# Language-model block: embedding, attention, bidirectional selective scan, low-rank feed-forward

A Trainium2 kernel in raw Bass, and a series of changes to it. Each change is traced through the code, then its result is given.

The kernel embeds tokens, projects them, runs softmax attention, then a forward and a reversed selective scan, and ends with a low-rank feed-forward stage; stages pass most data through DRAM scratch. In `mamba`, 16 steps (two directions, two batches, four chunks of 512) each run 64 tiles. While step s is scanned, the tensor engine fills the two `ps_a` banks with the fills numbered for step s + 1 in the slots of `PE_FROM`, and the scalar and vector engines empty them in the slots of `ACT_AT` and `DVE_AT`. For each tile the scalar engine makes `da`, the vector engine scans into `hs`, GPSIMD multiplies by C into `g`, and the tensor engine transposes and sums into `ps_y`. Counting semaphores order the engines: `number` and `takes` turn a fill into a count of `filled` or `taken`, and small rings are guarded by `h_ok`, `g_ok` and `bu_ps`.

## The inputs

The reference program's inputs, by name, type and shape:

~~~text
x: int32 [2, 2048]
L0_tok_emb: float32 [8000, 256]
L0_tok_wq: float32 [256, 256]
L0_tok_bq: float32 [256]
L0_tok_wk: float32 [256, 256]
L0_tok_bk: float32 [256]
L0_tok_wv: float32 [256, 256]
L0_tok_bv: float32 [256]
L0_tok_wo: float32 [256, 256]
L0_tok_bo: float32 [256]
L0_attn_f_in_w: float32 [1024, 256]
L0_attn_f_conv_w: float32 [512, 4]
L0_attn_f_conv_b: float32 [512]
L0_attn_f_xproj_w: float32 [48, 512]
L0_attn_f_dt_w: float32 [512, 16]
L0_attn_f_dt_b: float32 [512]
L0_attn_f_A_log: float32 [512, 16]
L0_attn_f_D: float32 [512]
L0_attn_f_out_w: float32 [256, 512]
L0_attn_b_in_w: float32 [1024, 256]
L0_attn_b_conv_w: float32 [512, 4]
L0_attn_b_conv_b: float32 [512]
L0_attn_b_xproj_w: float32 [48, 512]
L0_attn_b_dt_w: float32 [512, 16]
L0_attn_b_dt_b: float32 [512]
L0_attn_b_A_log: float32 [512, 16]
L0_attn_b_D: float32 [512]
L0_attn_b_out_w: float32 [256, 512]
L0_ffn_U1: float32 [256, 64]
L0_ffn_V1: float32 [64, 1024]
L0_ffn_b1: float32 [1024]
L0_ffn_U2: float32 [1024, 64]
L0_ffn_V2: float32 [64, 256]
L0_ffn_b2: float32 [256]
~~~

## The kernel

This version passes the check below. Parts that the changes do not touch are left out, as marked.

~~~python
import concourse.bass as bass
from concourse import mybir
from contextlib import ExitStack, contextmanager
import numpy as np
FP32 = mybir.dt.float32
BF16 = mybir.dt.bfloat16
I32 = mybir.dt.int32
U32 = mybir.dt.uint32
ALU = mybir.AluOpType
ACT = mybir.ActivationFunctionType
AX = mybir.AxisListType
P = 128
B, S, D = 2, 2048, 256
T = B * S
VOCAB = 8000
H, DK = 16, 16
HG = 4
G = B * H // HG
PARTS = 3
Q_PART = [0, 0, 1, 1, 0, 2, 1]
K_PART = [0, 1, 0, 1, 2, 0, 2]
KQ = DK * len(Q_PART)
KQM = KQ + PARTS
CH = 512
NC = S // CH
NT = S // P
KD = D // P
VW = 32
LN_EPS = 1e-5
DI, DS, DC, R = 512, 16, 4, 16
ND = DI // P
X_DT, X_B, X_C = 0, 32, 64
XPW = X_C + DS
FF, RK = 1024, 64
TWO_BF16_ONES = float(np.array([0x3F803F80], np.uint32).view(np.float32)[0])
ONE = 1
@contextmanager
def semaphores(nc):
    taken = []
    def sem(name, start=ONE):
        taken.append(nc.alloc_semaphore(name=name))
        if start:
            nc.sync.sem_inc(taken[-1], start)
        return taken[-1]
# ... lines 45 to 47 left out
def identity(pool, tile, cleared, done):
    pool.memset(tile, 0.0).then_inc(cleared, 1)
    pool.wait_ge(cleared, ONE + 1)
    pool.affine_select(out=tile, in_=tile, compare_op=ALU.not_equal, fill=1.0, base=0,
                       pattern=[[-1, tile.shape[1]]], channel_multiplier=1).then_inc(done, 1)
def embed_and_project(nc, sem, x, emb, weights, biases, q_scr, k_scr, v_all):
    with ExitStack() as ctx:
        def sb(name, shape, dt):
            return ctx.enter_context(nc.sbuf_tensor(name, shape, dt))
        def pb(name, shape, dt):
            return ctx.enter_context(nc.psum_tensor(name, shape, dt))
# ... lines 59 to 62 left out
        NI = T // P
# ... lines 64 to 89 left out
        def chunks(eng):
            with eng.Fori(0, B) as b:
                with eng.Fori(0, NC // 2) as j:
                    for buf in range(2):
                        yield b, j * 2 + buf, b * NC + j * 2 + buf, buf
        with nc.Block() as block:
            @block.sync
            def _(sp):
# ... lines 98 to 100 left out
                for bc, src in zip(b_col, biases):
                    sp.dma_start(bc[:, :], src.rearrange("(k p) -> p k", p=P),
                                 allow_slow_non_contiguous=True).then_inc(w_in, 16)
                sp.dma_start(bv_row[:, :], biases[2].partition_broadcast(P)).then_inc(w_in, 16)
                for b, c, n, buf in chunks(sp):
# ... lines 106 to 127 left out
            def _(pe):
                pe.wait_ge(ident_ok, ONE + 1)
                pe.wait_ge(ids_step, ONE + 4)
                nc.tensor.transpose(ps_t[:, 0, 0:NI], ids_f[:, 3], ident[0:NI, 0:NI]).then_inc(ids_col, 1)
                pe.wait_ge(ids_ok, ONE + 1)
                pe.wait_ge(w_in, ONE + 96)
# ... lines 134 to 160 left out
            def _(act):
                act.wait_ge(w_in, ONE + 96)
                for b, c, n, buf in chunks(act):
                    act.wait_ge(ht_ps, ONE + n + 1)
                    nc.scalar.activation(hT[:, buf], ps_t[:, :, :], ACT.Copy).then_inc(ht_ok, 1)
                    for a in range(2):
                        act.wait_ge(mm_done[a], ONE + n + 1)
# ... lines 168 to 172 left out
            def _(dve):
                dve.wait_ge(ids_in, ONE + 16)
                nc.vector.tensor_copy(ids_f[:, 0], ids_i[:, :]).then_inc(ids_step, 1)
                dve.wait_ge(ids_step, ONE + 1)
                nc.vector.tensor_scalar(ids_f[:, 1], ids_f[:, 0], 0.0, float(VOCAB), ALU.is_lt, ALU.mult).then_inc(ids_step, 1)
                dve.wait_ge(ids_step, ONE + 2)
                nc.vector.tensor_tensor(ids_f[:, 2], ids_f[:, 0], ids_f[:, 1], ALU.add).then_inc(ids_step, 1)
# ... lines 180 to 206 left out
def weight_transposes(nc, sem, sb, ident, banks, dirs, win_scr, xp_scr, dtw_scr, ow_scr):
# ... lines 208 to 218 left out
    for z in range(2):
        for m in range(2 * DI // P):
            for k in range(KD):
                blocks.append((win[:, z, m, k * P:(k + 1) * P], P, P,
                               [(win_t[:, z, k, m * P:(m + 1) * P], 0, P)]))
        for k in range(ND):
            cols = slice(k * P, (k + 1) * P)
            blocks.append((xp[:, z, cols], R + 2 * DS, P,
                           [(xp_t[:, z, k, X_DT:X_DT + R], 0, R), (xp_t[:, z, k, X_B:X_B + DS], R, R + DS),
                            (xp_t[:, z, k, X_C:X_C + DS], R + DS, R + 2 * DS)]))
            blocks.append((dtw[:, z, k], P, R, [(dtw_t[:, z, cols], 0, P)]))
            for m in range(KD):
                blocks.append((ow[:, z, m, cols], P, P, [(ow_t[:, z, k, m * P:(m + 1) * P], 0, P)]))
    def load(eng):
        for z, w in enumerate(dirs):
            eng.dma_start(win[:, z], w["in_w"].rearrange("(m p) k -> p m k", p=P)).then_inc(loaded, 16)
            eng.dma_start(xp[:, z], w["xproj_w"]).then_inc(loaded, 16)
            eng.dma_start(dtw[:, z], w["dt_w"].rearrange("(k p) r -> p k r", p=P)).then_inc(loaded, 16)
            eng.dma_start(ow[:, z], w["out_w"].rearrange("(m p) k -> p m k", p=P)).then_inc(loaded, 16)
    def clear():
        nc.gpsimd.memset(xp_t[:, :, :, :], 0.0).then_inc(pads_ok, 1)
    def transpose(pe, i):
        src, rows, cols, _ = blocks[i]
        if i == 0:
            pe.wait_ge(loaded, ONE + 8 * 16)
        if i >= len(banks):
            pe.wait_ge(copied, ONE + i - len(banks) + 1)
        nc.tensor.transpose(banks[i % len(banks)][0:cols, 0:rows], src, ident[0:rows, 0:rows]).then_inc(transposed, 1)
    def copy(act, i):
        _, rows, cols, dsts = blocks[i]
# ... lines 249 to 254 left out
    def store(eng):
        eng.wait_ge(copied, ONE + len(blocks))
        for z in range(2):
            eng.dma_start(win_scr[z].rearrange("(k p) m -> p k m", p=P), win_t[:, z]).then_inc(stored, 16)
            eng.dma_start(xp_scr[z], xp_t[:, z]).then_inc(stored, 16)
            eng.dma_start(dtw_scr[z], dtw_t[:, z]).then_inc(stored, 16)
            eng.dma_start(ow_scr[z], ow_t[:, z]).then_inc(stored, 16)
    return load, clear, transpose, copy, store, len(blocks), copied, stored
def attention(nc, sem, q_scr, k_scr, v_all, o_scr, weights):
    with ExitStack() as ctx:
        def sb(name, shape, dt):
            return ctx.enter_context(nc.sbuf_tensor(name, shape, dt))
        def pb(name, shape, dt):
            return ctx.enter_context(nc.psum_tensor(name, shape, dt))
# ... lines 269 to 274 left out
        NM = HG * NC
# ... lines 276 to 302 left out
        BLK = NM * NC
        AHEAD = 2
        NEG = 15
        ITEMS = BLK + 1
        def item(i):
            return i if i < NEG else i + 1
        def bank(i):
            return ps_m[:, item(i) % 3]
        ps_n = ps_m[0:PARTS * NM, NEG % 3].bitcast(BF16)[:, 0:P]
        def groups(eng, body):
            with eng.Fori(0, (G - 2) // 2) as i:
                for buf in range(2):
                    body(i * 2 + buf, buf, False)
            body(G - 2, 0, False)
            body(G - 1, 1, True)
        def groups_first(eng, body):
            body(0, 0, True, False)
            with eng.Fori(0, (G - 2) // 2) as i:
                body(i * 2 + 1, 1, False, False)
                body(i * 2 + 2, 0, False, False)
            body(G - 1, 1, False, True)
        with nc.Block() as block:
            @block.sync
            def _(sp):
                def load(g, buf, heads=range(HG), parts=range(len(Q_PART))):
                    for h in heads:
                        for stack, scr, part in ((k_st, k_scr, K_PART), (q_st, q_scr, Q_PART)):
                            src = scr.rearrange("a b (g h d) s -> a (b g) h d s", h=HG, d=DK)
                            for i in parts:
# ... lines 332 to 334 left out
                                if stack is k_st:
                                    sp.dma_start(dst[:, h], rows).then_inc(loaded[buf][h], 16)
                                else:
                                    sp.dma_start(dst[:, :, h], rows.rearrange("d (c s) -> d c s", s=CH)
# ... lines 339 to 354 left out
                def store_out(g, c):
                    sp.wait_ge(o_copied, ONE + g * NC + c + 1)
                    for h in range(HG):
                        sp.dma_start(o_scr[bass.ds(g, 1), h, :, bass.ds(c * CH, CH)].rearrange("g r s -> (g r) s"),
                                     o_sb[h * VW:h * VW + DK + 1, :]).then_inc(o_stored, 16)
# ... lines 360 to 373 left out
            def _(pool):
# ... lines 375 to 379 left out
                pool.wait_ge(a_ident_ok, ONE + 1)
                nc.gpsimd.tensor_copy(ident32[:, :], ident[:, :]).then_inc(ident32_ok, 1)
                w_clear()
                def stage_v(g, buf):
                    pool.nop(nofuse=True)
                    nc.gpsimd.tensor_copy(
                        v_st[:, buf, :, :, 0:DK],
                        v_all.rearrange("p b g t (h d) -> p (b g) t h d", d=DK)[:, bass.ds(g, 1)]
                        .rearrange("p g t h d -> p (g t) h d")).then_inc(v_staged, 1)
# ... lines 389 to 413 left out
            def _(pe):
                def max_blocks(m, buf, c, first, end, loads=None):
                    for i in range(first, end):
                        h, st, tc = i // 16, i // 4 % 4, i % 4
# ... lines 418 to 428 left out
                        nc.tensor.matmul(bank(i), q_st[0:KQ, buf, bass.ds(c, 1), h, st * P:(st + 1) * P].rearrange("p c n -> p (c n)"),
                                         k_st[0:KQ, buf, h, tc * CH:(tc + 1) * CH],
                                         start=True, stop=True).then_inc(m_scored, 1)
                def transpose_neg(m, read):
                    pe.wait_ge(neg_split, ONE + m + 1)
                    pe.wait_ge(m_maxed, ONE + read)
                    pe.nop(nofuse=True)
                    nc.tensor.transpose(ps_n, neg_parts[:, :, :].rearrange("p a m -> p (a m)"),
                                        ident[:, :]).then_inc(neg_ps, 1)
                def values(buf, t):
                    for h in range(HG):
                        last = nc.tensor.matmul(ps_o[h * VW:(h + 1) * VW, :], v_st[:, buf, t, h],
                                                probs[:, t % 2, h], start=t == 0, stop=t == NT - 1)
                    last.then_inc(pv_done, 1)
# ... lines 443 to 477 left out
                PER_BLOCK = 2
                W_BLOCKS = w_count // PER_BLOCK
# ... lines 480 to 506 left out
            def _(act):
                def copy_neg(m):
                    act.wait_ge(neg_ps, ONE + m + 1)
                    act.wait_ge(neg_in, ONE + 16 * PARTS * m)
                    nc.scalar.activation(neg_rows[:, :], ps_n, ACT.Copy).then_inc(neg_t, 1)
                def copy_out(e):
                    act.wait_ge(pv_done, ONE + NT * e)
                    act.wait_ge(o_stored, ONE + 16 * HG * (e - 1))
                    nc.scalar.activation(o_sb[:, :], ps_o[:, :], ACT.Copy).then_inc(o_copied, 1)
# ... lines 516 to 533 left out
                copy_neg(0)
                def body(g, buf, first, last):
                    chunk(g, 0, first, True)
                    with act.Fori(1, NC - 1 if last else NC) as c:
                        chunk(g, c, False, True)
                    if last:
                        chunk(g, NC - 1, False, False)
# ... lines 541 to 544 left out
            def _(dve):
                def maxima(m):
                    for i in range(BLK):
                        dve.wait_ge(m_scored, ONE + m * BLK + i + 1)
                        if i == 0:
                            dve.wait_ge(neg_ok, ONE + m)
                        nc.vector.reduce_max(mx[:, i // NC, i % NC:i % NC + 1], bank(i), AX.X).then_inc(m_maxed, 1)
                    dve.wait_ge(m_maxed, ONE + m * BLK + BLK + 2)
                    dve.wait_ge(neg_split, ONE + m)
                    nc.vector.reduce_max(neg[:, :], mx[:, :, :], AX.X, negate=True).then_inc(neg_ok, 1)
                for buf in range(2):
                    nc.vector.memset(k_st[96:128, buf].rearrange("p h s -> p (h s)").bitcast(FP32),
# ... lines 557 to 576 left out
def batch_chunks(eng):
    with eng.Fori(0, B) as b:
        with eng.Fori(0, NC // 2) as j:
            for buf in range(2):
                yield b, j * 2 + buf, b * NC + j * 2 + buf, buf
# ... lines 582 to 592 left out
def attention_out(nc, sem, o_scr, inv_scr, wo, bo, h_scr, xn_scr):
    with ExitStack() as ctx:
        def sb(name, shape, dt):
            return ctx.enter_context(nc.sbuf_tensor(name, shape, dt))
        def pb(name, shape, dt):
            return ctx.enter_context(nc.psum_tensor(name, shape, dt))
# ... lines 599 to 622 left out
        with nc.Block() as block:
# ... lines 624 to 642 left out
            def _(pool):
                identity(nc.gpsimd, ident[:, :], cleared, ident_ok)
                nc.gpsimd.memset(eps[:, :], LN_EPS).then_inc(eps_ok, 1)
# ... lines 646 to 667 left out
            def _(act):
# ... lines 669 to 673 left out
                for q in range(NC):
                    act.dma_start(inv_scr[:, q * CH:(q + 1) * CH], sums[q * rows:(q + 1) * rows, :]).then_inc(inv_stored, 16)
                act.wait_ge(eps_ok, ONE + 1)
                for b, c, n, buf in batch_chunks(act):
# ... lines 678 to 680 left out
                    act.wait_ge(x_stored[buf], ONE + (n - buf) * 8)
                    nc.scalar.activation(xt[:, buf], ps_t[:, buf], ACT.Copy).then_inc(t_ok, 1)
                    act.dma_start(h_scr[bass.ds(n * 4, 4)].rearrange("t p d -> p t d"), h[:, buf]).then_inc(h_stored[buf], 16)
                    act.wait_ge(t_ok, ONE + n + 1)
# ... lines 685 to 690 left out
            def _(dve):
                def scale(n, buf):
                    dve.wait_ge(in_ok[buf], ONE + (n - buf) * 32 + 64)
                    dve.wait_ge(h_ps, ONE + n - buf)
                    nc.vector.tensor_tensor(o_n[:, buf], o_in[:, buf], inv[:, buf], ALU.mult).then_inc(on_ok, 1)
                def norm(n, buf):
                    dve.wait_ge(h_ps, ONE + n + 1)
# ... lines 698 to 707 left out
NX = 2
NA = 2
TILES = ND * DS
NTB = CH // P
NDA, NHS, NG, NBU = 5, 8, 4, 3
LAG = 4
CQ = 2
CAP = 20.0
def mamba(nc, sem, dirs, win_scr, xp_scr, dtw_scr, xn_scr, y_scr, c_scr):
    with ExitStack() as ctx:
        def sb(name, shape, dt):
            return ctx.enter_context(nc.sbuf_tensor("m_" + name, shape, dt))
        def pb(name, shape, dt):
            return ctx.enter_context(nc.psum_tensor("m_" + name, shape, dt))
        def s_(name):
            return sem("m_" + name, 0)
        STEPS = 2 * B * NC
        LAST = STEPS * TILES
        def where(s):
            z, b, p = s // (B * NC), s // NC % B, s % NC
            return z, b, p, (NC - 1 - p if z else p)
        ident = sb("ident", [P, P], FP32)
        win = sb("win", [P, KD, 2 * DI], FP32)
        wxp = sb("wxp", [P, 2, ND, XPW], FP32)
        wdt = sb("wdt", [R, 2, DI], FP32)
        conv_w = sb("conv_w", [P, 2, ND, DC], FP32)
        cols = sb("cols", [P, 2, 3, ND], FP32)
        a_cur = sb("a_cur", [P, 2, ND, DS], FP32)
        taps = sb("taps", [P, 2, ND, DC, P], FP32)
        skips = sb("skips", [P, 2, ND, P], FP32)
        xn = sb("xn", [P, 2, KD, CH], FP32)
        xh = sb("xh", [P, ND, CH], FP32)
        halo = sb("halo", [P, ND, DC - 1], FP32)
        xc = sb("xc", [P, 2, ND, CH], FP32)
        zs = sb("zs", [P, 2, NTB, DI], FP32)
        ysb = sb("ysb", [P, ND, CH], FP32)
# ... lines 744 to 761 left out
        z_ok, x_ok, delta_ok, du_ok = s_("z_ok"), s_("x_ok"), s_("delta_ok"), s_("du_ok")
        capped, e_ok, ln_ok, halo_ok = s_("capped"), s_("e_ok"), s_("ln_ok"), s_("halo_ok")
        c_out, c_in = s_("c_out"), [s_("c_in0"), s_("c_in1")]
        bt_ok, da_ok, bu_ps, h_ok, carry_ok = s_("bt_ok"), s_("da_ok"), s_("bu_ps"), s_("h_ok"), s_("carry_ok")
        g_ok, summed, y_ok = s_("g_ok"), s_("summed"), s_("y_ok")
        stored = s_("stored")
        XH, CONV, YT, PROJ, BT, DELTA, Z, DUT = 0, 4, 8, 12, 13, 14, 18, 22
        FILLS = 26
        sequence = [*range(XH, YT), *range(PROJ, Z), *range(YT, PROJ), Z, *range(DUT, DUT + NTB), *range(Z + 1, DUT)]
        order = [(u, j) for u in range(STEPS + 2) for j in sequence
                 if (2 <= u if YT <= j < PROJ else u < STEPS)]
        by_act = [(u, j) for u, j in order if not (CONV <= j < YT or DELTA <= j < Z)]
        number = {x: f for f, x in enumerate(order)}
        takes = {x: f + 1 for f, x in enumerate(by_act)}
        def evacuated(eng, f):
# ... lines 777 to 779 left out
            elif DELTA <= j < Z:
                eng.wait_ge(delta_ok, u * ND + j - DELTA + 1)
            else:
                eng.wait_ge(taken, takes[u, j])
        parts = {j: KD if j < CONV or Z <= j < DUT else DC if j < YT else ND if j == PROJ else 1 for j in sequence}
        PE_FROM = {0: XH, 2: XH + 1, 4: XH + 2, 6: XH + 3,
                   8: CONV, 12: CONV + 1, 16: CONV + 2, 20: CONV + 3,
                   28: PROJ, 33: BT, 34: DELTA, 35: DELTA + 1, 40: DELTA + 2, 41: DELTA + 3,
                   44: YT, 45: YT + 1, 46: YT + 2, 47: YT + 3, 48: Z,
                   50: DUT, 51: DUT + 1, 52: DUT + 2, 53: DUT + 3, 54: Z + 1, 56: Z + 2, 58: Z + 3}
        PE_AT = {k + part: (j, part) for k, j in PE_FROM.items() for part in range(parts[j])}
        SKIP_AT = 5
        SILU, SOFTPLUS = FILLS, FILLS + 1
        ACT_AT = {5: XH, 7: XH + 1, 9: XH + 2, 11: XH + 3,
                  27: SILU, 35: PROJ, 37: BT, 39: SOFTPLUS, 45: SOFTPLUS + 1,
                  48: YT, 49: YT + 1, 50: YT + 2, 51: YT + 3, 53: Z,
                  54: DUT, 55: DUT + 1, 56: DUT + 2, 57: DUT + 3, 59: Z + 1, 61: Z + 2, 63: Z + 3}
        JOIN = FILLS
        DVE_AT = {11: CONV, 15: CONV + 1, 19: CONV + 2, 23: CONV + 3,
                  34: DELTA, 35: DELTA + 1, 37: JOIN, 38: JOIN + 1,
                  40: DELTA + 2, 41: DELTA + 3, 43: JOIN + 2, 44: JOIN + 3}
        DU_AT = 44
        GATE_AT = 2
        with nc.Block() as block:
            @block.sync
            def _(sp):
                def load_xn(s):
                    z, b, p, c = where(s)
                    if s >= 2:
                        sp.wait_ge(filled, number[s - 2, Z + NTB - 1] + 1)
                    sp.dma_start(xn[:, s % 2], xn_scr[b, :, c * CH:(c + 1) * CH].rearrange("(k p) s -> p k s", p=P)
                                 ).then_inc(xn_in[s % 2], 16)
                def load_win(z):
                    if z:
                        sp.wait_ge(filled, number[STEPS // 2 - 1, Z + NTB - 1] + 1)
                    for half in range(2):
                        sp.dma_start(win[:, :, half * DI:(half + 1) * DI],
                                     win_scr[z][:, half * DI:(half + 1) * DI].rearrange("(k p) m -> p k m", p=P)).then_inc(win_in, 16)
                def store_c(s):
                    sp.wait_ge(taken, takes[s, PROJ])
                    sp.dma_start(c_scr[s % 2], proj[X_C:X_C + DS, s % 2]).then_inc(c_out, 16)
                def load_c(s, h):
                    n = s * (DS // CQ) + h
                    if n >= 2:
                        sp.wait_ge(g_ok, (n - 1) * CQ * ND)
                    if h == 0:
                        sp.wait_ge(c_out, 16 * (s + 1))
                    sp.dma_start(cb[:, n % 2], c_scr[s % 2, h * CQ:(h + 1) * CQ].partition_broadcast(P)).then_inc(c_in[n % 2], 16)
                def store_y(s):
                    z, b, p, c = where(s)
                    sp.wait_ge(taken, takes[s + 2, YT + ND - 1])
                    sp.dma_start(y_scr[z][b, :, c * CH:(c + 1) * CH].rearrange("(k p) s -> p k s", p=P), ysb[:, :]).then_inc(stored, 16)
                load_xn(0)
                load_win(0)
                for z, w in enumerate(dirs):
                    sp.dma_start(conv_w[:, z], w["conv_w"].rearrange("(k p) c -> p k c", p=P)).then_inc(w_in, 16)
                    for i, name in enumerate(("conv_b", "dt_b", "D")):
                        sp.dma_start(cols[:, z, i], w[name].rearrange("(k p) -> p k", p=P),
                                     allow_slow_non_contiguous=True).then_inc(w_in, 16)
                    sp.dma_start(a_cur[:, z], w["A_log"].rearrange("(k p) n -> p k n", p=P)).then_inc(w_in, 16)
                    sp.dma_start(wxp[:, z], xp_scr[z]).then_inc(w_in, 16)
                    sp.dma_start(wdt[:, z], dtw_scr[z]).then_inc(w_in, 16)
                load_xn(1)
                store_c(0)
                load_c(0, 0)
                for s in range(STEPS):
                    load_c(s, 1)
                    if s + 2 < STEPS:
# ... lines 848 to 861 left out
            def _(pool):
                identity(nc.gpsimd, ident[:, :], cleared, ident_ok)
                def make_du(s):
                    pool.wait_ge(delta_ok, (s + 1) * ND)
                    pool.wait_ge(x_ok, s + 1)
                    if s:
                        pool.wait_ge(filled, number[s - 1, DUT + NTB - 1] + 1)
                    for dt in range(ND):
                        last = nc.gpsimd.tensor_tensor(du[:, dt], delta[:, s % 2, dt], xc[:, s % 2, dt], ALU.mult)
                    last.then_inc(du_ok, 1)
                make_du(0)
                for t in range(LAST):
# ... lines 874 to 880 left out
                    pool.wait_ge(h_ok, t + 1)
                    nc.gpsimd.tensor_tensor(g[:, t % NG], hs[:, t % NHS], cb[:, quarter % 2, n % CQ], ALU.mult).then_inc(g_ok, 1)
                    if k == DU_AT and s + 1 < STEPS:
                        make_du(s + 1)
            @block.tensor
            def _(pe):
                def fill(s, j, part):
                    z, b, p, c = where(s if s < STEPS else 0)
                    q, f = s % 2, number[s, j]
                    bank = ps_a[:, f % NA]
                    first, final = part == 0, part == parts[j] - 1
                    if f >= NA and first:
                        evacuated(pe, f - NA)
                    if j < CONV:
                        if j == XH and first:
                            pe.wait_ge(xn_in[q], 16 * (s // 2 + 1))
                            pe.wait_ge(win_in, 16 * 2 * (z + 1))
                        last = nc.tensor.matmul(bank, win[:, part, j * P:(j + 1) * P], xn[:, q, part], start=first, stop=final)
                    elif Z <= j < DUT:
                        tb = j - Z
                        last = nc.tensor.matmul(bank, xn[:, q, part, tb * P:(tb + 1) * P], win[:, part, DI:2 * DI], start=first, stop=final)
                    elif YT <= j < PROJ:
                        dt = j - YT
                        if dt == 0:
                            pe.wait_ge(y_ok, (s - 1) * ND)
                        for tb in range(NTB):
                            last = nc.tensor.transpose(bank[:, tb * P:(tb + 1) * P], zs[:, q, tb, dt * P:(dt + 1) * P], ident[:, :])
                    elif j < YT:
                        dt = j - CONV
                        if dt == 0 and first:
                            pe.wait_ge(taps_ok, 2 * z + 1)
                            pe.wait_ge(taken, takes[s, XH + ND - 1])
                        back = part
                        here, there = (slice(0, CH - back), slice(back, CH)) if z else (slice(back, CH), slice(0, CH - back))
                        last = nc.tensor.matmul(bank[:, here], taps[:, z, dt, DC - 1 - back], xh[:, dt, there],
                                                start=first, stop=final and p == 0)
                        for tap in range(DC - 1 if p and final else 0):
                            back = DC - 1 - tap
                            here, there = (slice(CH - back, CH), slice(0, back)) if z else (slice(0, back), slice(DC - 1 - back, DC - 1))
                            last = nc.tensor.matmul(bank[:, here], taps[:, z, dt, tap], halo[:, dt, there],
                                                    start=False, stop=tap == DC - 2)
                    elif j == PROJ:
                        if first:
                            pe.wait_ge(x_ok, s + 1)
                        last = nc.tensor.matmul(bank[0:XPW], wxp[:, z, part], xc[:, q, part], start=first, stop=final)
                    elif j == BT:
                        pe.wait_ge(taken, takes[s, PROJ])
                        for tb in range(NTB):
                            last = nc.tensor.transpose(bank[:, tb * DS:(tb + 1) * DS], proj[X_B:X_B + DS, q, tb * P:(tb + 1) * P],
                                                       ident[X_B:X_B + DS, X_B:X_B + DS])
                    elif j < Z:
                        dt = j - DELTA
                        last = nc.tensor.matmul(bank, wdt[:, z, dt * P:(dt + 1) * P], proj[X_DT:X_DT + R, q], start=True, stop=True)
                    else:
                        tb = j - DUT
                        if tb == 0:
                            pe.wait_ge(du_ok, s + 1)
                        for dt in range(ND):
                            last = nc.tensor.transpose(bank[:, dt * P:(dt + 1) * P], du[:, dt, tb * P:(tb + 1) * P], ident[:, :])
                    if final:
                        last.then_inc(filled, 1)
                def inject(t):
                    s, k = divmod(t, TILES)
                    n, i = divmod(k, ND)
                    pe.wait_ge(bt_ok, (s * DS + n + 1) * NTB)
                    if t >= NX:
                        pe.wait_ge(h_ok, t - NX + 1)
# ... lines 948 to 951 left out
                def add(t):
                    s, k = divmod(t, TILES)
                    n, i = divmod(k, ND)
                    if n == 0 and s:
                        pe.wait_ge(y_ok, (s - 1) * ND + i + 1)
                    pe.wait_ge(g_ok, t + 1)
                    for tb in range(NTB):
                        last = nc.tensor.matmul(ps_y[:, i, tb * P:(tb + 1) * P], g[:, t % NG, tb * P:(tb + 1) * P], ident[:, :],
                                                is_transpose=True, start=n == 0 and tb == 0,
                                                stop=n == DS - 1 and tb == NTB - 1)
                    last.then_inc(summed, 1)
                    if n == SKIP_AT:
                        for tb in range(NTB):
                            nc.tensor.matmul(ps_y[:, i, tb * P:(tb + 1) * P], xc[:, s % 2, i, tb * P:(tb + 1) * P], skips[:, where(s)[0], i],
                                             start=False, stop=False)
                pe.wait_ge(w_in, 16 * 14)
                pe.wait_ge(ident_ok, ONE + 1)
                pe.wait_ge(taps_ok, 2)
                for j in sequence:
                    if (0, j) in number:
                        for part in range(parts[j]):
                            fill(0, j, part)
                for t in range(LAST + LAG):
                    s, k = divmod(t, TILES)
                    if t < LAST:
                        inject(t)
                    if t >= LAG:
                        add(t - LAG)
                    if t < LAST and k in PE_AT and (s + 1, PE_AT[k][0]) in number:
                        fill(s + 1, *PE_AT[k])
                for j in range(YT, PROJ):
                    fill(STEPS + 1, j, 0)
            @block.scalar
            def _(act):
                def take(s, j):
                    z, b, p, c = where(s if s < STEPS else 0)
                    q, f = s % 2, number[s, j]
                    bank = ps_a[:, f % NA]
                    if j == XH and s:
                        act.wait_ge(filled, number[s - 1, CONV + ND - 1] + 1)
                        if p:
                            act.wait_ge(taken, takes[s - 1, XH + ND - 1])
                            nc.scalar.activation(halo[:, :, :], xh[:, :, 0:DC - 1] if z else xh[:, :, CH - (DC - 1):CH], ACT.Copy
                                                 ).then_inc(halo_ok, 1)
                            act.wait_ge(halo_ok, s // NC * (NC - 1) + p)
                    act.wait_ge(filled, f + 1)
                    if j < CONV:
                        nc.scalar.activation(xh[:, j], bank, ACT.Copy).then_inc(taken, 1)
                    elif j < PROJ:
                        if j == YT and s > 2:
                            act.wait_ge(stored, 16 * (s - 2))
                        nc.scalar.activation(ysb[:, j - YT], bank, ACT.Copy).then_inc(taken, 1)
                    elif j == PROJ:
                        if s >= 2:
                            act.wait_ge(c_out, 16 * (s - 1))
                        nc.scalar.activation(proj[:, q], bank[0:XPW], ACT.Copy).then_inc(taken, 1)
                    elif j == BT:
                        nc.scalar.activation(bt[:, q].rearrange("p t n -> p (t n)"), bank[:, 0:NTB * DS], ACT.Copy).then_inc(taken, 1)
                    elif j < DUT:
                        nc.scalar.activation(zs[:, q, j - Z], bank, ACT.Copy).then_inc(taken, 1)
                    else:
                        nc.scalar.activation(dut[:, q, j - DUT], bank, ACT.Copy).then_inc(taken, 1)
                def silu_x(s):
                    act.wait_ge(conved, (s + 1) * ND)
                    nc.scalar.activation(xc[:, s % 2], xc[:, s % 2], ACT.Silu).then_inc(x_ok, 1)
                def silu_z(s):
                    act.wait_ge(taken, takes[s, Z + NTB - 1])
                    nc.scalar.activation(zs[:, s % 2], zs[:, s % 2], ACT.Silu).then_inc(z_ok, 1)
                def softplus(s, half):
                    dts = slice(half * 2, half * 2 + 2)
                    act.wait_ge(capped, s * ND + half * 2 + 2)
                    nc.scalar.activation(delta[:, s % 2, dts], delta[:, s % 2, dts], ACT.Exp).then_inc(e_ok, 1)
                    act.wait_ge(e_ok, s * 2 + half + 1)
                    nc.scalar.activation(delta[:, s % 2, dts], delta[:, s % 2, dts], ACT.Ln, bias=1.0).then_inc(ln_ok, 1)
                def stage_a(s, j):
                    if j == SILU:
                        if s < STEPS:
                            silu_x(s)
                        if s:
                            silu_z(s - 1)
                        nc.scalar.preload_act_table_set("natural_log_exp_and_others")
                    elif j >= SOFTPLUS:
                        if s < STEPS:
                            softplus(s, j - SOFTPLUS)
                    elif (s, j) in number:
                        take(s, j)
                act.wait_ge(w_in, 16 * 14)
                nc.scalar.activation(a_cur[:, :], a_cur[:, :], ACT.Exp).then_inc(a_exp, 1)
                act.wait_ge(a_exp, 1)
                nc.scalar.activation(a_cur[:, :], a_cur[:, :], ACT.Copy, scale=-1.0).then_inc(a_ok, 1)
                for k in sorted(ACT_AT):
                    stage_a(0, ACT_AT[k])
                def turn(m, tb):
                    s, n = divmod(m, DS)
                    if n == 0:
                        act.wait_ge(taken, takes[s, DUT + tb])
                    if m >= NBU:
                        act.wait_ge(bu_ps, (m - NBU + 1) * ND)
                    nc.scalar.activation(bu[:, m % NBU, tb], dut[:, s % 2, tb], ACT.Copy, scale=bt[:, s % 2, tb, n:n + 1]).then_inc(bt_ok, 1)
                act.wait_ge(a_ok, 1)
                for tb in range(NTB):
                    turn(0, tb)
                for t in range(LAST):
# ... lines 1055 to 1058 left out
                        act.wait_ge(delta_ok, (s + 1) * ND)
                    if s * DS + n + 1 < STEPS * DS:
                        turn(s * DS + n + 1, i)
                    if t >= NDA:
                        act.wait_ge(h_ok, t - NDA + 1)
                    nc.scalar.activation(da[:, t % NDA], delta[:, q, i], ACT.Exp, scale=a_cur[:, z, i, n:n + 1]).then_inc(da_ok, 1)
                    if k in ACT_AT:
                        stage_a(s + 1, ACT_AT[k])
                for j in range(YT, PROJ):
                    take(STEPS + 1, j)
            @block.vector
            def _(dve):
                def take_conv(s, j):
# ... lines 1072 to 1085 left out
                def join(s, dt):
                    q, f = s % 2, number[s, DELTA + dt]
                    dve.wait_ge(ln_ok, s * 2 + dt // 2 + 1)
                    nc.vector.scalar_tensor_tensor(out=delta[:, q, dt], in0=ps_a[:, f % NA], scalar=cols[:, where(s)[0], 1, dt:dt + 1],
                                                   in1=delta[:, q, dt], op0=ALU.add, op1=ALU.max).then_inc(delta_ok, 1)
                def stage_a(s, j):
                    if j >= JOIN:
                        join(s, j - JOIN)
                    elif j >= DELTA:
                        cap(s, j - DELTA)
                    else:
                        take_conv(s, j)
                def gate(s, i):
                    dve.wait_ge(z_ok, s + 1)
                    dve.wait_ge(summed, s * TILES + (DS - 1) * ND + i + 1)
                    gated = zs[:, s % 2, :, i * P:(i + 1) * P]
                    nc.vector.tensor_tensor(gated, ps_y[:, i].rearrange("p (t d) -> p t d", d=P), gated, ALU.mult).then_inc(y_ok, 1)
                dve.wait_ge(w_in, 16 * 14)
                dve.wait_ge(ident_ok, ONE + 1)
                for z in range(2):
                    for dt in range(ND):
                        for tap in range(DC):
                            last = nc.vector.tensor_scalar(taps[:, z, dt, tap], ident[:, :], conv_w[:, z, dt, tap:tap + 1], None, ALU.mult)
                    last.then_inc(taps_ok, 1)
                    for dt in range(ND):
                        last = nc.vector.tensor_scalar(skips[:, z, dt], ident[:, :], cols[:, z, 2, dt:dt + 1], None, ALU.mult)
                    last.then_inc(taps_ok, 1)
                for k in sorted(DVE_AT):
                    stage_a(0, DVE_AT[k])
                for t in range(LAST):
                    s, k = divmod(t, TILES)
                    z, b, p, c = where(s)
# ... lines 1118 to 1122 left out
                    if p and i == 0:
                        dve.wait_ge(carry_ok, (s // NC * (NC - 1) + p - 1) * DS + n + 1)
                    dve.wait_ge(da_ok, t + 1)
                    dve.wait_ge(bu_ps, t + 1)
                    nc.vector.tensor_tensor_scan(hs[:, t % NHS, rev], da[:, t % NDA, rev], ps_x[:, t % NX, rev],
                                                 carry[:, n, i:i + 1] if p else 0.0, ALU.mult, ALU.add).then_inc(h_ok, 1)
                    if i == ND - 1 and p < NC - 1:
                        first = t % NHS - (ND - 1)
                        dve.wait_ge(h_ok, t + 1)
                        nc.vector.reduce_max(carry[:, n, :], hs[:, first:first + ND, end:end + 1], AX.X).then_inc(carry_ok, 1)
                    if s and k in range(GATE_AT, GATE_AT + ND):
                        gate(s - 1, k - GATE_AT)
# ... lines 1135 to 1138 left out
def mamba_out_and_ffn(nc, sem, y_scr, ow_scr, h_scr, u1, v1, b1, u2, v2, b2, out):
    NF = FF // P
    NY = 2 * DI // P
    NCH = T // CH
    with ExitStack() as ctx:
        def sb(name, shape, dt):
            return ctx.enter_context(nc.sbuf_tensor("ffn_" + name, shape, dt))
        def pb(name, shape, dt):
            return ctx.enter_context(nc.psum_tensor("ffn_" + name, shape, dt))
# ... lines 1148 to 1170 left out
        ps_pq = pb("ps_pq", [RK, CH], FP32)
        def s_(name, start=ONE):
            return sem("ffn_" + name, start)
        w_in, cleared, ident_ok, eps_ok = s_("w_in"), s_("cleared"), s_("ident_ok"), s_("eps_ok")
# ... lines 1175 to 1182 left out
        def chunks(eng, body):
            with eng.Fori(0, NCH // 2 - 1) as i:
                for buf in range(2):
                    body(2 * i + buf, buf, False)
            body(NCH - 2, 0, False)
            body(NCH - 1, 1, True)
        with nc.Block() as block:
# ... lines 1190 to 1202 left out
            def _(pool):
                identity(nc.gpsimd, ident[:, :], cleared, ident_ok)
                nc.gpsimd.memset(eps[:, :], LN_EPS).then_inc(eps_ok, 1)
# ... lines 1206 to 1232 left out
                    def down(k):
                        pe.wait_ge(g_ok, ONE + n * NF + k + 3)
                        return nc.tensor.matmul(ps_pq[:, :], wu2[:, k], hid[:, buf, k], start=k == 0, stop=k == NF - 1)
# ... lines 1236 to 1257 left out
            def _(act):
                def root(n):
                    act.wait_ge(mv_ok, ONE + n + 1)
                    nc.scalar.activation(std[:, :], mv[:, :, 1], ACT.Sqrt, bias=eps[:, :]).then_inc(std_ok, 1)
                def copy_t(n):
                    act.wait_ge(t_ps, ONE + n + 1)
                    nc.scalar.activation(xt[:, :, :], ps_t[:, :, :], ACT.Copy).then_inc(t_ok, 1)
                def body(n, buf, last_chunk):
                    act.wait_ge(p_ps, ONE + n + 1)
                    nc.scalar.activation(pt[:, :], ps_pq[:, :], ACT.Copy).then_inc(p_ok, 1)
                    for m in range(NF):
                        if m == ROOT_AT and not last_chunk:
# ... lines 1270 to 1273 left out
                    act.wait_ge(q_ps, ONE + n + 1)
                    nc.scalar.activation(qt[:, :], ps_pq[:, :], ACT.Copy).then_inc(q_ok, 1)
                    if not last_chunk:
                        copy_t(n + 1)
                    act.wait_ge(res_ok, ONE + n + 1)
                    act.dma_start(out[bass.ds(n * 4, 4)].rearrange("t p d -> p t d"), res[:, buf]).then_inc(stored[buf], 16)
                ROOT_AT = 3
                act.dma_start(bias2[:, :], b2.partition_broadcast(P)).then_inc(w_in, 16)
                act.dma_start(wu1[:, :, :], u1.rearrange("(k p) r -> p k r", p=P)).then_inc(w_in, 16)
                act.dma_start(bias1[:, :], b1.rearrange("(k p) -> p k", p=P), allow_slow_non_contiguous=True).then_inc(w_in, 16)
                act.dma_start(wv1[:, :], v1).then_inc(w_in, 16)
                act.dma_start(wu2[:, :, :], u2.rearrange("(k p) r -> p k r", p=P)).then_inc(w_in, 16)
# ... lines 1286 to 1305 left out
                def finish(n, buf):
                    dve.wait_ge(hb_ok, ONE + n + 1)
                    dve.wait_ge(o_ps, ONE + n + 1)
                    nc.vector.tensor_tensor(res[:, buf], ps_h[:, :, :], res[:, buf], ALU.add).then_inc(res_ok, 1)
                def body(n, buf, last_chunk):
                    if not last_chunk:
                        norm(n + 1, 1 - buf)
                    finish(n, buf)
# ... lines 1314 to 1316 left out
def lm_tower(nc, a, out):
    def scratch(name, shape, dt):
        return nc.dram_tensor(name, shape, dt, kind="Internal").ap()
# ... lines 1320 to 1333 left out
    with nc.sbuf_tensor("v_all", [P, B, H // HG, NT, HG * DK], FP32) as v_all:
# ... lines 1335 to 1347 left out
def kernel(**inputs):
# ... lines 1349 to 1352 left out
    for name, value in inputs.items():
        value = np.ascontiguousarray(value)
        arrays[f"in_{name}_dram"] = value
        args[name] = nc.dram_tensor(f"in_{name}_dram", value.shape, mybir.dt.from_np(value.dtype), kind="ExternalInput").ap()
    out = nc.dram_tensor("out_0_dram", (B, S, D), FP32, kind="ExternalOutput").ap()
# ... lines 1358 to 1361 left out
~~~

## The check

Each version is built for the chip and then run in the instruction-level simulator with its race detector on. The run must end, and the outputs must be finite and agree with the reference within bounds. A version can fail by a data race (a PSUM bank conflict among them), a semaphore race, a deadlock, NaN or inf, wrong values, a read of memory that it has not written, or a refusal by the build. The simulator fills memory that was never written with NaN and refuses most reads of bytes that still belong to an earlier tile.

## Change 1, to the kernel above

~~~diff
--- before.py
+++ after.py
@@ -908,7 +908,7 @@
                     elif j < YT:
                         dt = j - CONV
                         if dt == 0 and first:
-                            pe.wait_ge(taps_ok, 2 * z + 1)
+                            pe.wait_ge(taps_ok, z + 1)
                             pe.wait_ge(taken, takes[s, XH + ND - 1])
                         back = part
                         here, there = (slice(0, CH - back), slice(back, CH)) if z else (slice(back, CH), slice(0, CH - back))
~~~

The wait on taps_ok ahead of each direction's first convolution fill drops from 2 * z + 1 to z + 1, while the vector engine still increments taps_ok after taps and after skips. Two things are to be checked: whether every write of taps[:, 1] is ordered before the first z = 1 fill reads it, and whether skips[:, 1] is complete before add reads it.

The vector engine increments `taps_ok` four times: `taps[:, 0]`, `skips[:, 0]`, `taps[:, 1]`, `skips[:, 1]`. For z = 0 the wait is 1 in both forms; for z = 1 it is now 2, which `pe.wait_ge(taps_ok, 2)` has already met, so it orders nothing. The first z = 1 step is 8, and its first convolution fill runs in slot 8 of step 7, tile 456. `inject(456)` precedes it and waits for `h_ok` 455. The scans that post `h_ok` follow both directions' `taps` and `skips` loops in the vector engine's program. On that in-order engine the increment of a later scan, once waited for, covers the earlier writes; here the wait asks for 455 scans. Every write of `taps[:, 1]` is ordered first.

`add` reads `skips[:, 1]` first at n = `SKIP_AT` = 5 of step 8, tile 532. It waits for `g_ok` 533, and GPSIMD posts that only after `pool.wait_ge(h_ok, t + 1)`, again behind the same loops. `skips[:, 1]` is complete when it is read.

Verdict: it passes the check.

Result: the version passed the check.

## Change 2, to the kernel above

~~~diff
--- before.py
+++ after.py
@@ -29,8 +29,8 @@
 LN_EPS = 1e-5
 DI, DS, DC, R = 512, 16, 4, 16
 ND = DI // P
-X_DT, X_B, X_C = 0, 32, 64
-XPW = X_C + DS
+X_DT, X_B, X_C, X_DT2 = 0, 32, 64, 96
+XPW = X_DT2 + R
 FF, RK = 1024, 64
 TWO_BF16_ONES = float(np.array([0x3F803F80], np.uint32).view(np.float32)[0])
 ONE = 1
@@ -224,7 +224,7 @@
         for k in range(ND):
             cols = slice(k * P, (k + 1) * P)
             blocks.append((xp[:, z, cols], R + 2 * DS, P,
-                           [(xp_t[:, z, k, X_DT:X_DT + R], 0, R), (xp_t[:, z, k, X_B:X_B + DS], R, R + DS),
+                           [(xp_t[:, z, k, X_DT:X_DT + R], 0, R), (xp_t[:, z, k, X_DT2:X_DT2 + R], 0, R), (xp_t[:, z, k, X_B:X_B + DS], R, R + DS),
                             (xp_t[:, z, k, X_C:X_C + DS], R + DS, R + 2 * DS)]))
             blocks.append((dtw[:, z, k], P, R, [(dtw_t[:, z, cols], 0, P)]))
             for m in range(KD):
@@ -729,7 +729,7 @@
         ident = sb("ident", [P, P], FP32)
         win = sb("win", [P, KD, 2 * DI], FP32)
         wxp = sb("wxp", [P, 2, ND, XPW], FP32)
-        wdt = sb("wdt", [R, 2, DI], FP32)
+        wdt = sb("wdt", [XPW, 2, DI], FP32)
         conv_w = sb("conv_w", [P, 2, ND, DC], FP32)
         cols = sb("cols", [P, 2, 3, ND], FP32)
         a_cur = sb("a_cur", [P, 2, ND, DS], FP32)
@@ -784,7 +784,7 @@
         parts = {j: KD if j < CONV or Z <= j < DUT else DC if j < YT else ND if j == PROJ else 1 for j in sequence}
         PE_FROM = {0: XH, 2: XH + 1, 4: XH + 2, 6: XH + 3,
                    8: CONV, 12: CONV + 1, 16: CONV + 2, 20: CONV + 3,
-                   28: PROJ, 33: BT, 34: DELTA, 35: DELTA + 1, 40: DELTA + 2, 41: DELTA + 3,
+                   28: PROJ, 33: BT, 34: DELTA, 40: DELTA + 2,
                    44: YT, 45: YT + 1, 46: YT + 2, 47: YT + 3, 48: Z,
                    50: DUT, 51: DUT + 1, 52: DUT + 2, 53: DUT + 3, 54: Z + 1, 56: Z + 2, 58: Z + 3}
         PE_AT = {k + part: (j, part) for k, j in PE_FROM.items() for part in range(parts[j])}
@@ -838,7 +838,8 @@
                                      allow_slow_non_contiguous=True).then_inc(w_in, 16)
                     sp.dma_start(a_cur[:, z], w["A_log"].rearrange("(k p) n -> p k n", p=P)).then_inc(w_in, 16)
                     sp.dma_start(wxp[:, z], xp_scr[z]).then_inc(w_in, 16)
-                    sp.dma_start(wdt[:, z], dtw_scr[z]).then_inc(w_in, 16)
+                    for first in (X_DT, X_DT2):
+                        sp.dma_start(wdt[first:first + R, z], dtw_scr[z]).then_inc(w_in, 16)
                 load_xn(1)
                 store_c(0)
                 load_c(0, 0)
@@ -930,7 +931,8 @@
                                                        ident[X_B:X_B + DS, X_B:X_B + DS])
                     elif j < Z:
                         dt = j - DELTA
-                        last = nc.tensor.matmul(bank, wdt[:, z, dt * P:(dt + 1) * P], proj[X_DT:X_DT + R, q], start=True, stop=True)
+                        rows = slice(X_DT2, X_DT2 + R) if dt % 2 else slice(X_DT, X_DT + R)
+                        last = nc.tensor.matmul(bank, wdt[rows, z, dt * P:(dt + 1) * P], proj[rows, q], start=True, stop=True)
                     else:
                         tb = j - DUT
                         if tb == 0:
@@ -979,6 +981,8 @@
                         add(t - LAG)
                     if t < LAST and k in PE_AT and (s + 1, PE_AT[k][0]) in number:
                         fill(s + 1, *PE_AT[k])
+                        if PE_AT[k][0] in (DELTA, DELTA + 2):
+                            fill(s + 1, PE_AT[k][0] + 1, 0)
                 for j in range(YT, PROJ):
                     fill(STEPS + 1, j, 0)
             @block.scalar
@@ -1035,7 +1039,7 @@
                             softplus(s, j - SOFTPLUS)
                     elif (s, j) in number:
                         take(s, j)
-                act.wait_ge(w_in, 16 * 14)
+                act.wait_ge(w_in, 16 * 16)
                 nc.scalar.activation(a_cur[:, :], a_cur[:, :], ACT.Exp).then_inc(a_exp, 1)
                 act.wait_ge(a_exp, 1)
                 nc.scalar.activation(a_cur[:, :], a_cur[:, :], ACT.Copy, scale=-1.0).then_inc(a_ok, 1)
@@ -1100,7 +1104,7 @@
                     dve.wait_ge(summed, s * TILES + (DS - 1) * ND + i + 1)
                     gated = zs[:, s % 2, :, i * P:(i + 1) * P]
                     nc.vector.tensor_tensor(gated, ps_y[:, i].rearrange("p (t d) -> p t d", d=P), gated, ALU.mult).then_inc(y_ok, 1)
-                dve.wait_ge(w_in, 16 * 14)
+                dve.wait_ge(w_in, 16 * 16)
                 dve.wait_ge(ident_ok, ONE + 1)
                 for z in range(2):
                     for dt in range(ND):
~~~

The time-step projection is computed into a second row group at X_DT2, wdt gets a second copy there, and DELTA fills are issued in pairs. Two things are to be checked: whether the tensor engine, waiting for 16 * 14 on w_in, reads wdt and wxp only after all their loads land, and whether each pair's evacuated waits can be met while pe stands in that slot.

Per direction `w_in` now counts one `conv_w` load, three `cols`, one `a_cur`, one `wxp` and two `wdt`: eight, so sixteen loads and 256 increments. ACT and DVE wait for `16 * 16`, the full total, while PE keeps `pe.wait_ge(w_in, 16 * 14)`. The Trainium skill's DMA page says that up to 16 DMA engines post each load's increments independently and that completion is not first-in first-out per issuing engine. Any 224 of the 256 increments satisfy PE's wait, so it identifies no set of finished loads. That is a semaphore race. A chip would not be harmed here: PE also waits for `taps_ok` 2, which DVE posts after all 256, before any fill reads `wxp` or `wdt`.

In slot 34 the second fill needs BT taken, ACT slot 37, whose `da` needs scan 32. In slot 40 the pair needs joins in DVE slots 37 and 38, fed by ACT slot 39. Those tiles are already injected, so the pairs proceed. The check fails at PE's `w_in` wait.

Verdict: it fails with a semaphore race.

Result: the version failed with a semaphore race.

~~~text
SemaphoreRace: PE (I-13888) waits for semaphore $102 m_w_in >= 224, which can be met by SP (I-10186) (incremented it to 16), SP (I-10187) (incremented it to 32), SP (I-10188) (incremented it to 48), SP (I-10189) (incremented it to 64), SP (I-10190) (incremented it to 80), SP (I-10191) (incremented it to 96), SP (I-10192) (incremented it to 112), SP (I-10193) (incremented it to 128), SP (I-10194) (incremented it to 144), SP (I-10195) (incremented it to 160), SP (I-10196) (incremented it to 176), SP (I-10197) (incremented it to 192), SP (I-10198) (incremented it to 208), SP (I-10199) (incremented it to 224) and also by SP (I-10188) (incremented it to 48), SP (I-10189) (incremented it to 64), SP (I-10190) (incremented it to 80), SP (I-10191) (incremented it to 96), SP (I-10192) (incremented it to 112), SP (I-10193) (incremented it to 128), SP (I-10194) (incremented it to 144), SP (I-10195) (incremented it to 160), SP (I-10196) (incremented it to 176), SP (I-10197) (incremented it to 192), SP (I-10198) (incremented it to 208), SP (I-10199) (incremented it to 224), SP (I-10200) (incremented it to 240), SP (I-10201) (incremented it to 256): on hardware the wait may pass after either.
~~~

## Change 3, to the kernel above

~~~diff
--- before.py
+++ after.py
@@ -29,8 +29,8 @@
 LN_EPS = 1e-5
 DI, DS, DC, R = 512, 16, 4, 16
 ND = DI // P
-X_DT, X_B, X_C = 0, 32, 64
-XPW = X_C + DS
+X_DT, X_B, X_C, X_DT2 = 0, 32, 64, 96
+XPW = X_DT2 + R
 FF, RK = 1024, 64
 TWO_BF16_ONES = float(np.array([0x3F803F80], np.uint32).view(np.float32)[0])
 ONE = 1
@@ -224,7 +224,7 @@
         for k in range(ND):
             cols = slice(k * P, (k + 1) * P)
             blocks.append((xp[:, z, cols], R + 2 * DS, P,
-                           [(xp_t[:, z, k, X_DT:X_DT + R], 0, R), (xp_t[:, z, k, X_B:X_B + DS], R, R + DS),
+                           [(xp_t[:, z, k, X_DT:X_DT + R], 0, R), (xp_t[:, z, k, X_DT2:X_DT2 + R], 0, R), (xp_t[:, z, k, X_B:X_B + DS], R, R + DS),
                             (xp_t[:, z, k, X_C:X_C + DS], R + DS, R + 2 * DS)]))
             blocks.append((dtw[:, z, k], P, R, [(dtw_t[:, z, cols], 0, P)]))
             for m in range(KD):
@@ -729,7 +729,7 @@
         ident = sb("ident", [P, P], FP32)
         win = sb("win", [P, KD, 2 * DI], FP32)
         wxp = sb("wxp", [P, 2, ND, XPW], FP32)
-        wdt = sb("wdt", [R, 2, DI], FP32)
+        wdt = sb("wdt", [XPW, 2, DI], FP32)
         conv_w = sb("conv_w", [P, 2, ND, DC], FP32)
         cols = sb("cols", [P, 2, 3, ND], FP32)
         a_cur = sb("a_cur", [P, 2, ND, DS], FP32)
@@ -784,7 +784,7 @@
         parts = {j: KD if j < CONV or Z <= j < DUT else DC if j < YT else ND if j == PROJ else 1 for j in sequence}
         PE_FROM = {0: XH, 2: XH + 1, 4: XH + 2, 6: XH + 3,
                    8: CONV, 12: CONV + 1, 16: CONV + 2, 20: CONV + 3,
-                   28: PROJ, 33: BT, 34: DELTA, 35: DELTA + 1, 40: DELTA + 2, 41: DELTA + 3,
+                   28: PROJ, 33: BT, 34: DELTA, 40: DELTA + 2,
                    44: YT, 45: YT + 1, 46: YT + 2, 47: YT + 3, 48: Z,
                    50: DUT, 51: DUT + 1, 52: DUT + 2, 53: DUT + 3, 54: Z + 1, 56: Z + 2, 58: Z + 3}
         PE_AT = {k + part: (j, part) for k, j in PE_FROM.items() for part in range(parts[j])}
@@ -838,7 +838,8 @@
                                      allow_slow_non_contiguous=True).then_inc(w_in, 16)
                     sp.dma_start(a_cur[:, z], w["A_log"].rearrange("(k p) n -> p k n", p=P)).then_inc(w_in, 16)
                     sp.dma_start(wxp[:, z], xp_scr[z]).then_inc(w_in, 16)
-                    sp.dma_start(wdt[:, z], dtw_scr[z]).then_inc(w_in, 16)
+                    for first in (X_DT, X_DT2):
+                        sp.dma_start(wdt[first:first + R, z], dtw_scr[z]).then_inc(w_in, 16)
                 load_xn(1)
                 store_c(0)
                 load_c(0, 0)
@@ -930,7 +931,8 @@
                                                        ident[X_B:X_B + DS, X_B:X_B + DS])
                     elif j < Z:
                         dt = j - DELTA
-                        last = nc.tensor.matmul(bank, wdt[:, z, dt * P:(dt + 1) * P], proj[X_DT:X_DT + R, q], start=True, stop=True)
+                        rows = slice(X_DT2, X_DT2 + R) if dt % 2 else slice(X_DT, X_DT + R)
+                        last = nc.tensor.matmul(bank, wdt[rows, z, dt * P:(dt + 1) * P], proj[rows, q], start=True, stop=True)
                     else:
                         tb = j - DUT
                         if tb == 0:
@@ -964,7 +966,7 @@
                         for tb in range(NTB):
                             nc.tensor.matmul(ps_y[:, i, tb * P:(tb + 1) * P], xc[:, s % 2, i, tb * P:(tb + 1) * P], skips[:, where(s)[0], i],
                                              start=False, stop=False)
-                pe.wait_ge(w_in, 16 * 14)
+                pe.wait_ge(w_in, 16 * 16)
                 pe.wait_ge(ident_ok, ONE + 1)
                 pe.wait_ge(taps_ok, 2)
                 for j in sequence:
@@ -979,6 +981,8 @@
                         add(t - LAG)
                     if t < LAST and k in PE_AT and (s + 1, PE_AT[k][0]) in number:
                         fill(s + 1, *PE_AT[k])
+                        if PE_AT[k][0] in (DELTA, DELTA + 2):
+                            fill(s + 1, PE_AT[k][0] + 1, 0)
                 for j in range(YT, PROJ):
                     fill(STEPS + 1, j, 0)
             @block.scalar
@@ -1035,7 +1039,7 @@
                             softplus(s, j - SOFTPLUS)
                     elif (s, j) in number:
                         take(s, j)
-                act.wait_ge(w_in, 16 * 14)
+                act.wait_ge(w_in, 16 * 16)
                 nc.scalar.activation(a_cur[:, :], a_cur[:, :], ACT.Exp).then_inc(a_exp, 1)
                 act.wait_ge(a_exp, 1)
                 nc.scalar.activation(a_cur[:, :], a_cur[:, :], ACT.Copy, scale=-1.0).then_inc(a_ok, 1)
@@ -1100,7 +1104,7 @@
                     dve.wait_ge(summed, s * TILES + (DS - 1) * ND + i + 1)
                     gated = zs[:, s % 2, :, i * P:(i + 1) * P]
                     nc.vector.tensor_tensor(gated, ps_y[:, i].rearrange("p (t d) -> p t d", d=P), gated, ALU.mult).then_inc(y_ok, 1)
-                dve.wait_ge(w_in, 16 * 14)
+                dve.wait_ge(w_in, 16 * 16)
                 dve.wait_ge(ident_ok, ONE + 1)
                 for z in range(2):
                     for dt in range(ND):
~~~

The time-step rows and wdt are duplicated at X_DT2, DELTA fills are issued in pairs over the two row groups, and three engines wait for sixteen loads. Two things are to be checked: whether the second fill's evacuated wait can be met without ACT or DVE needing later PE work, and whether proj and wdt hold matching, fully written rows at X_DT2.

`number` places BT, DELTA and DELTA + 1 to DELTA + 3 consecutively, and `NA` is 2. In slot 34 DELTA + 1 therefore waits for BT's `taken`, posted in ACT slot 37. Before it, `da` asks `h_ok` for scan 32 and `turn` asks `bu_ps` for 32 tiles of the step; PE has injected through tile 34 and filled BT in slot 33. In slot 40 DELTA + 3 waits for the join in DVE slot 38. That join needs `ln_ok` from ACT slot 39, which needs scan 34 and the caps of DVE slots 34 and 35, both filled in slot 34. No wait reaches past an injected tile.

The copies put weight rows 0 to 15 at both `X_DT` and `X_DT2`, and `clear` zeroes the gaps of `xp_t`. PROJ writes `bank[0:XPW]`, 112 rows, and `take` copies all of them into `proj`. Both `wdt` row ranges load the same `dtw_scr[z]`, and row 96 starts a row group for both operands. Eight loads per direction make sixteen, equal to all three waits.

Verdict: it passes the check.

Result: the version passed the check.

## Change 4, on top of change 3

~~~diff
--- before.py
+++ after.py
@@ -734,7 +734,7 @@
         cols = sb("cols", [P, 2, 3, ND], FP32)
         a_cur = sb("a_cur", [P, 2, ND, DS], FP32)
         taps = sb("taps", [P, 2, ND, DC, P], FP32)
-        skips = sb("skips", [P, 2, ND, P], FP32)
+        skip = sb("skip", [P, ND, CH], FP32)
         xn = sb("xn", [P, 2, KD, CH], FP32)
         xh = sb("xh", [P, ND, CH], FP32)
         halo = sb("halo", [P, ND, DC - 1], FP32)
@@ -765,6 +765,7 @@
         bt_ok, da_ok, bu_ps, h_ok, carry_ok = s_("bt_ok"), s_("da_ok"), s_("bu_ps"), s_("h_ok"), s_("carry_ok")
         g_ok, summed, y_ok = s_("g_ok"), s_("summed"), s_("y_ok")
         stored = s_("stored")
+        skip_ok, skipped = s_("skip_ok"), s_("skipped")
         XH, CONV, YT, PROJ, BT, DELTA, Z, DUT = 0, 4, 8, 12, 13, 14, 18, 22
         FILLS = 26
         sequence = [*range(XH, YT), *range(PROJ, Z), *range(YT, PROJ), Z, *range(DUT, DUT + NTB), *range(Z + 1, DUT)]
@@ -784,21 +785,22 @@
         parts = {j: KD if j < CONV or Z <= j < DUT else DC if j < YT else ND if j == PROJ else 1 for j in sequence}
         PE_FROM = {0: XH, 2: XH + 1, 4: XH + 2, 6: XH + 3,
                    8: CONV, 12: CONV + 1, 16: CONV + 2, 20: CONV + 3,
-                   28: PROJ, 33: BT, 34: DELTA, 40: DELTA + 2,
-                   44: YT, 45: YT + 1, 46: YT + 2, 47: YT + 3, 48: Z,
-                   50: DUT, 51: DUT + 1, 52: DUT + 2, 53: DUT + 3, 54: Z + 1, 56: Z + 2, 58: Z + 3}
+                   28: PROJ, 33: BT, 36: DELTA, 41: DELTA + 2,
+                   45: YT, 46: YT + 1, 47: YT + 2, 48: YT + 3, 49: Z,
+                   51: DUT, 52: DUT + 1, 53: DUT + 2, 54: DUT + 3, 55: Z + 1, 57: Z + 2, 59: Z + 3}
         PE_AT = {k + part: (j, part) for k, j in PE_FROM.items() for part in range(parts[j])}
-        SKIP_AT = 5
+        SKIP_AT = 10
+        SCALE_AT = 38
         SILU, SOFTPLUS = FILLS, FILLS + 1
         ACT_AT = {5: XH, 7: XH + 1, 9: XH + 2, 11: XH + 3,
-                  27: SILU, 35: PROJ, 37: BT, 39: SOFTPLUS, 45: SOFTPLUS + 1,
+                  27: SILU, 35: PROJ, 37: BT, 40: SOFTPLUS, 46: SOFTPLUS + 1,
                   48: YT, 49: YT + 1, 50: YT + 2, 51: YT + 3, 53: Z,
-                  54: DUT, 55: DUT + 1, 56: DUT + 2, 57: DUT + 3, 59: Z + 1, 61: Z + 2, 63: Z + 3}
+                  55: DUT, 56: DUT + 1, 57: DUT + 2, 58: DUT + 3, 59: Z + 1, 61: Z + 2, 63: Z + 3}
         JOIN = FILLS
         DVE_AT = {11: CONV, 15: CONV + 1, 19: CONV + 2, 23: CONV + 3,
-                  34: DELTA, 35: DELTA + 1, 37: JOIN, 38: JOIN + 1,
-                  40: DELTA + 2, 41: DELTA + 3, 43: JOIN + 2, 44: JOIN + 3}
-        DU_AT = 44
+                  36: DELTA, 37: DELTA + 1, 39: JOIN, 40: JOIN + 1,
+                  41: DELTA + 2, 42: DELTA + 3, 45: JOIN + 2, 46: JOIN + 3}
+        DU_AT = 46
         GATE_AT = 2
         with nc.Block() as block:
             @block.sync
@@ -909,7 +911,7 @@
                     elif j < YT:
                         dt = j - CONV
                         if dt == 0 and first:
-                            pe.wait_ge(taps_ok, 2 * z + 1)
+                            pe.wait_ge(taps_ok, z + 1)
                             pe.wait_ge(taken, takes[s, XH + ND - 1])
                         back = part
                         here, there = (slice(0, CH - back), slice(back, CH)) if z else (slice(back, CH), slice(0, CH - back))
@@ -963,9 +965,11 @@
                                                 stop=n == DS - 1 and tb == NTB - 1)
                     last.then_inc(summed, 1)
                     if n == SKIP_AT:
+                        pe.wait_ge(skip_ok, s * ND + i + 1)
                         for tb in range(NTB):
-                            nc.tensor.matmul(ps_y[:, i, tb * P:(tb + 1) * P], xc[:, s % 2, i, tb * P:(tb + 1) * P], skips[:, where(s)[0], i],
-                                             start=False, stop=False)
+                            last = nc.tensor.matmul(ps_y[:, i, tb * P:(tb + 1) * P], skip[:, i, tb * P:(tb + 1) * P], ident[:, :],
+                                                    is_transpose=True, start=False, stop=False)
+                        last.then_inc(skipped, 1)
                 pe.wait_ge(w_in, 16 * 16)
                 pe.wait_ge(ident_ok, ONE + 1)
                 pe.wait_ge(taps_ok, 2)
@@ -1045,6 +1049,10 @@
                 nc.scalar.activation(a_cur[:, :], a_cur[:, :], ACT.Copy, scale=-1.0).then_inc(a_ok, 1)
                 for k in sorted(ACT_AT):
                     stage_a(0, ACT_AT[k])
+                def scale_skip(s, i):
+                    if s and i == 0:
+                        act.wait_ge(skipped, s * ND)
+                    nc.scalar.activation(skip[:, i], xc[:, s % 2, i], ACT.Copy, scale=cols[:, where(s)[0], 2, i:i + 1]).then_inc(skip_ok, 1)
                 def turn(m, tb):
                     s, n = divmod(m, DS)
                     if n == 0:
@@ -1066,6 +1074,8 @@
                     if t >= NDA:
                         act.wait_ge(h_ok, t - NDA + 1)
                     nc.scalar.activation(da[:, t % NDA], delta[:, q, i], ACT.Exp, scale=a_cur[:, z, i, n:n + 1]).then_inc(da_ok, 1)
+                    if SCALE_AT <= k < SCALE_AT + ND:
+                        scale_skip(s, k - SCALE_AT)
                     if k in ACT_AT:
                         stage_a(s + 1, ACT_AT[k])
                 for j in range(YT, PROJ):
@@ -1110,9 +1120,6 @@
                     for dt in range(ND):
                         for tap in range(DC):
                             last = nc.vector.tensor_scalar(taps[:, z, dt, tap], ident[:, :], conv_w[:, z, dt, tap:tap + 1], None, ALU.mult)
-                    last.then_inc(taps_ok, 1)
-                    for dt in range(ND):
-                        last = nc.vector.tensor_scalar(skips[:, z, dt], ident[:, :], cols[:, z, 2, dt:dt + 1], None, ALU.mult)
                     last.then_inc(taps_ok, 1)
                 for k in sorted(DVE_AT):
                     stage_a(0, DVE_AT[k])
~~~

The skip term moves from matmuls with skips to a scaled copy skip on the scalar engine, transposed into ps_y, and several slots shift. Two things are to be checked: whether scale_skip reads xc after silu_x and rewrites skip only after its transposes, with all of this ordered by semaphores, and whether the shifted slots and the skip_ok wait leave no cycle among engines.

`silu_x(s)` posts `x_ok`; PE's PROJ fill waits for `x_ok` s + 1, and ACT's `take` of PROJ waits for that fill in slot 35 of the step before, ahead of `scale_skip` in slots 38 to 41. The next writer of that `xc` half is the convolution in DVE slot 11 of step s + 1, behind a `da_ok` wait on a later ACT instruction. `skipped` rises four times a step and `act.wait_ge(skipped, s * ND)` asks for all earlier steps; PE reads `skip` after `skip_ok` s * ND + i + 1. Reads and rewrites are ordered.

With `LAG` 4, PE needs copy i in slot 44 + i; ACT makes it in slot 38 + i, needing scan 33 + i. `SOFTPLUS` in ACT slot 40 needs caps filled in PE slot 36. Slot 36 needs BT, ACT slot 37; slot 41 needs joins in DVE slots 39 and 40. YT in slot 45 needs JOIN + 2 in DVE slot 45, fed by ACT slot 46, which needs scan 41. `taps_ok` totals 2 and no wait asks more. From YT + 2 on, fills wait on ACT slots at most two past their own, whose `da` needs a scan five tiles back, and DUT waits on GPSIMD slot 46. No circle remains.

Verdict: it passes the check.

Result: the version passed the check.

## Change 5, on top of change 4

~~~diff
--- before.py
+++ after.py
@@ -768,7 +768,7 @@
         skip_ok, skipped = s_("skip_ok"), s_("skipped")
         XH, CONV, YT, PROJ, BT, DELTA, Z, DUT = 0, 4, 8, 12, 13, 14, 18, 22
         FILLS = 26
-        sequence = [*range(XH, YT), *range(PROJ, Z), *range(YT, PROJ), Z, *range(DUT, DUT + NTB), *range(Z + 1, DUT)]
+        sequence = [*range(XH, YT), *range(PROJ, Z), *range(YT, PROJ), Z, Z + 1, *range(DUT, DUT + NTB), Z + 2, Z + 3]
         order = [(u, j) for u in range(STEPS + 2) for j in sequence
                  if (2 <= u if YT <= j < PROJ else u < STEPS)]
         by_act = [(u, j) for u, j in order if not (CONV <= j < YT or DELTA <= j < Z)]
@@ -786,21 +786,21 @@
         PE_FROM = {0: XH, 2: XH + 1, 4: XH + 2, 6: XH + 3,
                    8: CONV, 12: CONV + 1, 16: CONV + 2, 20: CONV + 3,
                    28: PROJ, 33: BT, 36: DELTA, 41: DELTA + 2,
-                   45: YT, 46: YT + 1, 47: YT + 2, 48: YT + 3, 49: Z,
-                   51: DUT, 52: DUT + 1, 53: DUT + 2, 54: DUT + 3, 55: Z + 1, 57: Z + 2, 59: Z + 3}
+                   44: YT, 45: YT + 1, 46: YT + 2, 47: YT + 3, 48: Z, 50: Z + 1,
+                   52: DUT, 53: DUT + 1, 54: DUT + 2, 55: DUT + 3, 56: Z + 2, 58: Z + 3}
         PE_AT = {k + part: (j, part) for k, j in PE_FROM.items() for part in range(parts[j])}
         SKIP_AT = 10
         SCALE_AT = 38
         SILU, SOFTPLUS = FILLS, FILLS + 1
         ACT_AT = {5: XH, 7: XH + 1, 9: XH + 2, 11: XH + 3,
                   27: SILU, 35: PROJ, 37: BT, 40: SOFTPLUS, 46: SOFTPLUS + 1,
-                  48: YT, 49: YT + 1, 50: YT + 2, 51: YT + 3, 53: Z,
-                  55: DUT, 56: DUT + 1, 57: DUT + 2, 58: DUT + 3, 59: Z + 1, 61: Z + 2, 63: Z + 3}
+                  48: YT, 49: YT + 1, 50: YT + 2, 51: YT + 3, 53: Z, 55: Z + 1,
+                  56: DUT, 57: DUT + 1, 58: DUT + 2, 59: DUT + 3, 61: Z + 2, 63: Z + 3}
         JOIN = FILLS
         DVE_AT = {11: CONV, 15: CONV + 1, 19: CONV + 2, 23: CONV + 3,
                   36: DELTA, 37: DELTA + 1, 39: JOIN, 40: JOIN + 1,
-                  41: DELTA + 2, 42: DELTA + 3, 45: JOIN + 2, 46: JOIN + 3}
-        DU_AT = 46
+                  41: DELTA + 2, 42: DELTA + 3, 44: JOIN + 2, 45: JOIN + 3}
+        DU_AT = 45
         GATE_AT = 2
         with nc.Block() as block:
             @block.sync
~~~

Z + 1 moves ahead of the DUT fills in sequence, PE_FROM and ACT_AT, and the YT fills, later joins and DU_AT come one slot earlier. Two things are to be checked: whether YT at slot 44 can wait on JOIN + 2 while SOFTPLUS + 1 stays at 46 without a deadlock, and whether PE_FROM and ACT_AT follow the order that number and takes count.

YT follows DELTA + 3 in `sequence`, so with `NA` = 2 its fill in PE slot 44 waits for DELTA + 2's `delta_ok`, posted by JOIN + 2 in DVE slot 44. That slot's scan 44 needs `inject(44)`, which PE issued before the fill. The join needs `ln_ok` from SOFTPLUS + 1 in ACT slot 46. There `da` asks for scan 41 and `turn` for `bu_ps` 40 of the step; the caps of DVE slots 41 and 42 were filled in PE slot 41. `add(40)` needs the `g` of tile 40, which needs scan 40, and the `skip` copy of ACT slot 38. PE leaves slot 44. JOIN + 3 and `DU_AT` meet at 45 likewise, after `inject(45)`. From YT + 2 on, fills wait on ACT slots at most two past their own, whose `da` needs a scan five tiles back.

`sequence` now reads YT to YT + 3, Z, Z + 1, four DUT, Z + 2, Z + 3. `PE_FROM` has 44 to 47, 48, 50, 52 to 55, 56, 58, and each two-part Z ends before the next entry. `ACT_AT` has 48 to 51, 53, 55, 56 to 59, 61, 63. Both follow the order that `number` and `takes` count. DUT + 3 is taken in slot 59, before `turn` first needs the DUT tiles in slots 60 to 63.

Verdict: it passes the check.

Result: the version passed the check.
